# A change to a kernel

A Trainium2 kernel in raw Bass. Each change is traced through the code before it is run; then its result is given, and at the end why.

## The inputs

The reference program's inputs, by name, type and shape:

~~~text
L0_attn_x: float32 [4, 2048, 256]
L0_attn_Wq: float32 [256, 256]
L0_attn_Wk: float32 [256, 256]
L0_attn_Wv: float32 [256, 256]
L0_attn_Wo: float32 [256, 256]
L0_attn_bo: float32 [256]
L0_ffn_w1: float32 [8, 256, 128]
L0_ffn_b1: float32 [8, 128]
L0_ffn_w2: float32 [8, 128, 256]
L0_ffn_b2: float32 [8, 256]
L0_ffn_centroids: float32 [8, 256]
L0_ffn_w_route: float32 [8, 256]
~~~

## The kernel

This version passes the check below. Parts that the changes do not touch are left out, as marked.

~~~python
import math
from collections import namedtuple
from contextlib import ExitStack
import concourse.bass as bass
from concourse import mybir
F32 = mybir.dt.float32
BF16 = mybir.dt.bfloat16
F32R = mybir.dt.float32r
I32 = mybir.dt.int32
ALU = mybir.AluOpType
ACT = mybir.ActivationFunctionType
AX = mybir.AxisListType
P = 128
B, N, D = 4, 2048, 256
H, HD = 16, 16
E, F = 8, 128
CH = 512
NC = N // CH
NCH = B * NC
TT = CH // P
KD = D // P
JH = 4
NG = H // JH
NKB = N // P
R = 3
# ... lines 26 to 28 left out
SIDES = 2
PAIRS = JH // SIDES
ROWS = P // SIDES
# ... lines 32 to 34 left out
AHEAD = 5
GROUPS = B * NG
KEPT = 83968
# ... lines 38 to 40 left out
def done(n):
    return n + 1 + LEAD
def two_before(n):
    return n - 1 + LEAD
def wait_alone(eng, semaphore, value, passed):
    eng.wait_ge(semaphore, value)
    eng.sem_inc(passed, 1)
def where(eng, flag, value):
    return eng.If(eng.value_load(flag[0:1, 0:1], min_val=0, max_val=1) == value)
def layer_kernel(nc, x, wqkv, wo, bo, w1, b1, w2, b2, lowest, cent, wr, cos, sin, tri, causal, head_mask, ident, out):
    ctx = ExitStack()
    with ctx:
        def sb(name, shape, dt=F32):
            return ctx.enter_context(nc.sbuf_tensor(name, shape, dt))
# ... lines 55 to 61 stand in the diff
        last = nc.sbuf_usable_end // 32 * 32
        sb("kept", [P, (KEPT + 64) // 4])
        kept = Area(nc, first, first + KEPT)
        ident_sb = kept("ident_sb", [P, P])
        load_const(nc, ctx, sb, sem, ident, ident_sb)
        bounded = kept("bounded", [1, 1], I32)
        projection = kept.offset
        weights = ExpertWeights(kept, sem)
        weights.inputs(kept)
        chunks = ChunkInputs(Area(nc, weights.inputs_at, first + KEPT), [sem(f"c_att_loaded{u}") for u in range(2)], x,
                             att_dram)
        attend(nc, ctx, Area(nc, projection, first + KEPT), Area(nc, first + KEPT + 64, last), x, wqkv, cos, sin,
               head_mask, tri, causal, ident_sb, bank, bounded, parts_dram, v_dram, att_dram, chunks,
               Area(nc, chunks.end, first + KEPT), weights, (wo, bo, w1, b1, w2, b2, lowest, cent, wr), out)
class Area:
    def __init__(self, nc, offset, end):
        self.nc, self.offset, self.end = nc, offset, end
    def __call__(self, name, shape, dt=F32):
        t = self.nc.alloc_sbuf_tensor_at(name, shape, dt, offset=self.offset)
        self.offset += (4 * math.prod(shape[1:]) + 31) // 32 * 32
        assert self.offset <= self.end, (name, self.offset, self.end)
        return t
def load_const(nc, ctx, sb, sem, ident, ident_sb):
    loaded = sem("ident_loaded")
    with nc.Block() as block:
        @block.sync
# ... lines 88 to 99 stand in the diff
        self.x_sb = [sb(f"c_x_sb{u}", [P, TT, D]) for u in range(2)]
        self.loaded, self.x, self.att_dram, self.end = loaded, x, att_dram, sb.offset
    def load(self, sp, n, u):
        sp.dma_start(self.att_sb[u][:], self.att_dram[bass.ds(n, 1)].rearrange("o (k p) t -> p (o k) t", p=P))\
          .then_inc(self.loaded[u], 16)
        sp.dma_start(self.x_sb[u][:], self.x[bass.ds(n * CH, CH), :].rearrange("(t p) d -> p t d", p=P))\
          .then_inc(self.loaded[u], 16)
LOADS = 2 * SIDES * R + 1
def qk_loads(heads, parts_dram, b, g, t=(slice(0, N), slice(0, N))):
    for to, picked, q in ((heads.q, QPART, 0), (heads.k, KPART, 1)):
        for side in range(SIDES):
            for r, part in enumerate(picked):
                row = side * ROWS + r * HD
                by_head = parts_dram[part, q, bass.ds(b, 1)].rearrange("o (d g j s) t -> s d (o g) j t", g=NG, j=PAIRS, s=SIDES)
                if t[q] is not None:
                    yield (to[row:row + HD, :, t[q]].bitcast(F32),
                           by_head[side, :, bass.ds(g, 1), :, t[q]].rearrange("d o j t -> d (o j) t"))
def load_heads(sp, heads, parts_dram, v_dram, b, g, loaded, queries=slice(0, NC), keys=slice(0, NC)):
    tokens = [None if chunks is None else slice(chunks.start * CH, chunks.stop * CH) for chunks in (queries, keys)]
    for to, source in qk_loads(heads, parts_dram, b, g, tokens):
# ... lines 120 to 126 stand in the diff
        self.wo_sb = [sb(f"c_wo{i}", [P, KD, D], F32R) for i in range(2)]
        self.bo_sb = sb("c_bo", [P, TT, D])
        self.w1_sb = [sb(f"c_w1{i}", [P, KD, E, F], F32R) for i in range(2)]
        self.b1_sb = sb("c_b1", [P, E])
        self.w2_sb = [sb(f"c_w2{i}", [P, E, D], F32R) for i in range(2)]
        self.b2_in = sb("c_b2_in", [3 * E, D])
        self.lowest_sb = sb("c_lowest", [3 * E, 1])
        self.b2_high = sb("c_b2_high", [3 * E, D], F32R)
        self.b2_sb = sb("c_b2", [3 * E, D], F32R)
        self.cent_sb = sb("c_cent", [E, D])
        self.cent_sq = sb("c_cent_sq", [E, D])
        self.cent_n = sb("c_cent_n", [E, 1])
        self.cent_s = sb("c_cent_s", [E, 1])
        self.cent_half = sb("c_cent_half", [E, 1])
        self.wr_sb = sb("c_wr", [E, D])
        self.loaded = sem("c_weights_loaded")
# ... lines 143 to 153 left out
    def load(self, sp, wo, bo, w1, b1, w2, b2, lowest, cent, wr):
# ... lines 155 to 161 left out
        for to, source in transfers:
            sp.dma_start(to, source).then_inc(self.loaded, 16)
        self.count = len(transfers)
    def highs(self, nc, dve):
# ... lines 166 to 169 left out
        dve.wait_ge(self.loaded, 16 * self.count)
# ... lines 171 to 192 left out
class Part:
    def __init__(self, c, kb, at, off, width):
        self.c, self.kb = c, kb
        self.columns, self.queries = slice(at, at + width), slice(off, off + width)
        self.tokens = slice(c * CH + off, c * CH + off + width)
        self.keys = slice(kb * P, (kb + 1) * P)
class Step:
    def __init__(self, g, *parts):
        self.g, self.parts = g, parts
        self.masked = [p.columns.start // P for p in parts if p.kb >= p.c * TT]
def step_order():
    order = []
    def full(c):
        return [Step(g, Part(c, kb, 0, 0, CH)) for kb in range(c * TT)]
# ... lines 207 to 212 left out
    def alternate(diagonal, blocks):
        for i, block in enumerate(blocks):
# ... lines 215 to 231 left out
Q, K, V = 2, 4, 6
UNITS = 8
# ... lines 234 to 238 left out
LATER = NCH - AHEAD
# ... lines 240 to 242 left out
    i, at = place(n)
# ... lines 244 to 257 left out
def attend(nc, ctx, kept, area, x, wqkv, cos, sin, head_mask, tri, causal, ident_sb, bank, bounded, parts_dram, v_dram,
# ... lines 259 to 264 left out
    sums = area("b_sums", [P, CH // (2 * HD)])
# ... lines 266 to 278 left out
    f_var = area("f_var", [P, TT])
    f_rstd = area("f_rstd", [P, TT])
    minus_half = area("f_minus_half", [P, TT])
    qkv_loaded = [sem(f"b_qkv_loaded{u}") for u in range(2)]
    over_first = Area(nc, area.offset, area.end)
    over_both = Area(nc, area.offset, area.end)
    groups = [Heads(area, qkv_loaded[0], 0)]
    over_first.end = area.offset
    over_probs, over_heads = Area(nc, area.offset, area.end), None
    PB = 8
    probs = [area(f"b_probs{i}", [P, 2, CH]) for i in range(PB)]
    over_probs.end = area.offset
    top = Area(nc, area.end - 4 * (2 * PAIRS * N + NKB * JH * 2 * HD), area.end)
    assert area.offset <= top.offset
# ... lines 293 to 299 stand in the diff
    over_both.end = over_probs.end
    opens, experts_run, experts_out_stored = experts(nc, ctx, chunks, weights, ident_sb, bank, out,
                             {"between": between, "kept": behind_chunks, "first": over_first,
                              "probs": Area(nc, over_probs.offset, over_probs.end),
                              "second": Area(nc, over_heads.offset, over_heads.end)})
    unbounded_run = attend_unbounded(nc, ctx, causal, ident_sb, bank, parts_dram, v_dram, att_dram, groups[1], chunks,
                                     over_both)
    homes = (kept, over_probs)
    x_sb = [homes[u](f"a_x{u}", [P, TT, D]) for u in range(2)]
    xn = [homes[u](f"a_xn{u}", [P, TT, D]) for u in range(2)]
    xnT = [[homes[u](f"a_xnT{u}{i}", [P, KD, CH], F32R) for i in range(2)] for u in range(2)]
    over_w_in = Area(nc, over_probs.offset, over_probs.end)
    w_in = over_probs("a_w_in", [P, KD, 3 * D])
    gram = over_probs("a_gram", [P, NT, KD * P])
    head_sb = over_probs("a_head_mask", [P, D])
    homes = (kept, over_heads)
    cosed = [homes[q](f"a_cosed{q}", [P, KD, CH]) for q in range(2)]
    sined = [homes[q](f"a_sined{q}", [P, KD, CH]) for q in range(2)]
# ... lines 318 to 324 stand in the diff
    gram_step = sem("a_gram_step")
    limits_turned = sem("a_limits_turned")
    weights_loaded = sem("a_weights_loaded")
    angles_loaded = [sem(f"a_angles_loaded{c}") for c in range(NC)]
    x_loaded = [sem(f"a_x_loaded{u}") for u in range(2)]
    consts_set = sem("a_consts_set")
    ln_step = sem("a_ln_step")
    var_ready = sem("a_var_ready")
    std_ready = sem("a_std_ready")
    factors_ready = sem("a_factors_ready")
    shift_ready = sem("a_shift_ready")
    xn_ready = sem("a_xn_ready")
    xnT_summed = sem("a_xnT_summed")
    xnT_high_ready = sem("a_xnT_high_ready")
# ... lines 339 to 350 left out
    v_stored = [sem(f"a_v_stored{u}") for u in range(2)]
# ... lines 352 to 358 left out
    unit_read = sem("f_unit_read")
# ... lines 360 to 378 left out
    for n, step in enumerate(steps):
        for part in step.parts:
            first_of.setdefault((step.g, part.c), n)
            last_of[step.g, part.c] = n
    finished = sorted(last_of, key=last_of.get)
    finished_at = {last_of[chunk]: z for z, chunk in enumerate(finished)}
    group_end = [max(last_of[g, c] for c in range(NC)) for g in range(GROUPS)]
# ... lines 386 to 390 left out
    for n, step in enumerate(steps):
        for part in step.parts:
            chunk = step.g, part.c
# ... lines 394 to 402 left out
    def scores_slot(m):
        return slot(ring_at[True, m])
    def unit_slot(j):
        return slot(ring_at[False, j])
    def batch_and_chunk(n):
        return n // NC, n % NC
    def all_out(sp, at):
        for stored in experts_out_stored:
            sp.wait_ge(stored, 16 * ((at + NCH) // 2 + 1))
    with nc.Block() as block:
        @block.sync
        def _(sp):
            def load_x(n, to, loaded):
                sp.dma_start(to[:], x[n * CH:(n + 1) * CH, :].rearrange("(t p) d -> p t d", p=P)).then_inc(loaded, 16)
            def store_v(n, v, stored):
                b, c = batch_and_chunk(n)
                sp.dma_start(v_dram[b, :, :, c * TT:(c + 1) * TT, :].rearrange("p g t r -> p g (t r)"),
                             v[:].rearrange("p g t j r -> p g (t j r)")).then_inc(stored, 16)
            def store_parts(n, q, pair, stored):
                b, c = batch_and_chunk(n)
                for i in range(2):
                    sp.dma_start(parts_dram[i, q, b, :, c * CH:(c + 1) * CH].rearrange("(k p) t -> p k t", p=P),
                                 pair[:, i].bitcast(F32)).then_inc(stored, 16)
            def load_angles(c):
                for to, source in ((cos_sb, cos), (sin_sb, sin)):
                    sp.dma_start(to[:, c * CH:(c + 1) * CH], source[:, c * CH:(c + 1) * CH]).then_inc(angles_loaded[c], 16)
            load_x(0, x_sb[0], x_loaded[0])
            sp.dma_start(w_in[:], wqkv.rearrange("(k p) n -> p k n", p=P)).then_inc(weights_loaded, 16)
            load_x(1, x_sb[1], x_loaded[1])
            load_angles(0)
            sp.dma_start(head_sb[:], head_mask).then_inc(head_loaded, 16)
            load_angles(1)
            sp.wait_ge(xn_ready, 1 + LEAD)
            load_x(2, x_sb[0], x_loaded[0])
# ... lines 437 to 439 left out
            def all_stored(n):
                for u in range(2):
                    count = (n - u + 2) // 2
                    sp.wait_ge(parts_stored[u], 16 * STORES * (count + 1))
                    sp.wait_ge(v_stored[u], 16 * (count + 1))
            for n in range(AHEAD):
                u = n % 2
                for later in ((n + 3, n + 4) if n == 0 else (n + 4,)):
                    if later < AHEAD:
                        sp.wait_ge(xn_ready, done(later - 2))
                        load_x(later, x_sb[later % 2], x_loaded[later % 2])
                if n + 3 == AHEAD:
                    sp.wait_ge(xn_ready, done(AHEAD - 1))
                    load_x(AHEAD, x_sb[0], f_x_loaded)
                if n == 4:
                    all_stored(3)
                    load_heads(sp, groups[0], parts_dram, v_dram, 0, 0, groups[0].loaded, slice(3, 4), slice(2, 4))
                sp.wait_ge(v_ready, done(n))
                store_v(n, v_sb[u], v_stored[u])
# ... lines 459 to 461 left out
                if n == 2:
                    all_stored(1)
                    load_heads(sp, groups[0], parts_dram, v_dram, 0, 0, first_loaded, slice(0, 2), slice(0, 2))
                if n == 3:
                    all_stored(2)
                    load_heads(sp, groups[0], parts_dram, v_dram, 0, 0, second_loaded, slice(2, 3), None)
            def load_later(i):
                sp.wait_ge(f_xn_ready, i)
                load_x(AHEAD + i, x_sb[0], f_x_loaded)
            load_later(1)
            all_stored(AHEAD - 1)
            load_heads(sp, groups[1], parts_dram, v_dram, 0, 1, groups[1].loaded)
            def store_chunk(z):
                g, c = finished[z]
                sp.wait_ge(o_ready, z + 1)
                for j in range(JH):
                    row = (g % NG * JH + j) * HD
                    sp.dma_start(att_dram[g // NG * NC + c, row:row + HD, :],
                                 o_norm[z % 2][j * 2 * HD:j * 2 * HD + HD, :]).then_inc(o_stored[z % 2], 16)
            def load_group(g):
                sp.wait_ge(steps_summed, group_end[g - 2] + 1)
                if g % NG == 0:
                    projected = g + NC - AHEAD
# ... lines 485 to 487 left out
                load_heads(sp, groups[g % 2], parts_dram, v_dram, g // NG, g % NG, groups[g % 2].loaded)
            for n in range(len(steps)):
                g, at = place(n)
                if at == 4 and g == GROUPS - 2:
                    sp.wait_ge(weights.low_ready, 1)
                    for k in range(2):
                        sp.wait_ge(o_stored[k], 16 * JH * (NC * NG // 2))
                    for n in range(2):
                        chunks.load(sp, n, n)
                if at == 5 and g >= 1:
                    store_chunk(NC * g - 1)
# ... lines 499 to 505 left out
                if at == 13:
                    store_chunk(NC * g)
                if at == 18 and g < LATER:
                    sp.wait_ge(f_part_low, 2 * g + 1)
                    store_parts(AHEAD + g, 0, parts[0][0], f_parts_stored[0])
                if at == 22:
                    store_chunk(NC * g + 1)
                if at == 28:
                    store_chunk(NC * g + 2)
                if at == 29 and g + 2 < LATER:
                    load_later(g + 2)
                if at == 31 and g < LATER:
                    sp.wait_ge(unit_read, (g + 1) * UNITS)
                    store_v(AHEAD + g, v_sb[0], f_v_stored)
                if at == 33 and g < LATER:
                    sp.wait_ge(f_part_low, 2 * g + 2)
                    store_parts(AHEAD + g, 1, parts[0][1], f_parts_stored[1])
            store_chunk(len(finished) - 1)
            for k in range(2):
                sp.wait_ge(o_stored[k], 16 * JH * len(finished) // 2)
# ... lines 526 to 534 left out
        def _(pe):
# ... lines 536 to 564 left out
            for n in range(AHEAD):
                u = n % 2
                pe.wait_ge(xnT_ready, done(n))
                for t in range(NT):
# ... lines 569 to 575 left out
                    if t == KD - 1 and n + 1 < AHEAD:
# ... lines 577 to 583 left out
            def slot_free(r):
                if r >= 3:
# ... lines 586 to 588 left out
                    else:
                        pe.wait_ge(unit_read, j + 1)
                elif r >= 1:
                    pe.wait_ge((rot_ready[0], k_read)[r - 1], AHEAD + 1)
            def scores(m):
                n, pair = m // 2, m % PAIRS
                g, parts = steps[n].g, steps[n].parts
                c, kb = parts[0].c, parts[0].kb
                if g == 0 and pair == 0:
# ... lines 598 to 601 left out
                    if c == 2 and kb == c * TT:
# ... lines 603 to 606 left out
                for part in parts:
                    for side in range(SIDES):
                        of = slice(side * ROWS, side * ROWS + R * HD)
                        mm = pe.matmul(scores_slot(m)[:, side, part.columns], k_sb[g % 2][of, pair, part.keys],
                                       q_sb[g % 2][of, pair, part.tokens], start=True, stop=True)
                mm.then_inc(scores_summed, 1)
            def outputs(n):
                g, parts = steps[n].g, steps[n].parts
                if steps[n].masked:
                    pe.wait_ge(probs_masked, masks_by[n + 1])
                else:
                    pe.wait_ge(probs_ready, 2 * n + 2)
                for i, part in enumerate(parts):
                    chunk = g, part.c
                    if first_of[chunk] == n:
                        if freed_by[chunk]:
                            pe.wait_ge(o_copied, freed_by[chunk])
                        else:
                            pe.wait_ge(v_ready, done(AHEAD - 1))
                            if half[chunk] == 1:
                                pe.wait_ge(gram_step, 5)
# ... lines 628 to 634 stand in the diff
                if kind == ROUTE:
                    opens.route_turned(pe, to[:, 0, :])
                elif kind in (P0A, P0B):
                    opens.projected(pe, 0, 0, kind - P0A, to[:, 0, :])
                elif kind == T0:
                    opens.turned(pe, 0, 0, to)
                elif kind == ROUTED0:
                    opens.routed(pe, 0, 0, to[:, 0, :])
                elif kind == BACK0:
                    opens.scored_back(pe, 0, to[:, 0, :])
                elif kind in (P1A, P1B):
                    opens.projected(pe, 1, 1, kind - P1A, to[:, 0, :])
                else:
                    opens.turned(pe, 1, 1, to)
            def unit(j):
                i, kind = j // UNITS, j % UNITS
# ... lines 651 to 655 left out
                if kind < Q:
                    pe.wait_ge(f_xn_ready, i + 1)
                    for t in range(TT):
                        mm = pe.transpose(to[:, 0, t * P:(t + 1) * P], xn[0][:, t, kind * P:(kind + 1) * P], ident_sb[:])
                elif kind < V:
                    pe.wait_ge(unit_read, i * UNITS + Q)
                    mm = qk_column(to[:, 0, :], kind - Q, 0)
                else:
                    for t in range(2):
                        mm = v_rows(to[:, 0, t * D:(t + 1) * D], 2 * (kind - V) + t, 0)
# ... lines 666 to 670 left out
            pe.wait_ge(v_ready, done(AHEAD - 1))
# ... lines 672 to 698 left out
        def _(act):
# ... lines 700 to 707 left out
            def normed(n, u):
                act.wait_ge(factors_ready, n + 1)
                act.wait_ge(xn_ready, done(n) - 1)
                for t in range(TT):
                    ins = nc.scalar.activation(shift[:, t], mv[:, t, 0:1], ACT.Copy, scale=rstd[:, 1, t:t + 1])
                ins.then_inc(shift_ready, 1)
                act.wait_ge(shift_ready, n + 1)
                act.wait_ge(xnT_summed, two_before(n))
                for t in range(TT):
                    ins = nc.scalar.activation(xn[u][:, t], x_sb[u][:, t], ACT.Identity, bias=shift[:, t],
                                               scale=rstd[:, 0, t:t + 1])
                ins.then_inc(xn_ready, 1)
            def turned(n, u):
                act.wait_ge(xnT_summed, done(n))
                nc.scalar.copy(xnT[u][0][:], bank[:, 0:KD, :]).then_inc(xnT_high_ready, 1)
            def high(n, u, q):
                act.wait_ge(rot_ready[q], n + 2)
                nc.scalar.copy(parts[u][q][:, 0], rot[u][q][:]).then_inc(part_high, 1)
# ... lines 726 to 728 left out
            act.wait_ge(consts_set, 4)
            spread(0)
            normed(0, 0)
            spread(1)
            turned(0, 0)
            normed(1, 1)
            spread(2)
            turned(1, 1)
            q_high(0, 0)
            for n in range(AHEAD):
                u = n % 2
                if n + 2 < AHEAD:
                    normed(n + 2, u)
# ... lines 742 to 748 stand in the diff
                if n + 3 < AHEAD:
                    spread(n + 3)
                if n + 2 < AHEAD:
                    turned(n + 2, u)
                if n + 1 < AHEAD:
                    q_high(n + 1, 1 - u)
            act.wait_ge(part_low, done(AHEAD - 2) * 2)
            for m in range(2 * len(steps)):
                act.wait_ge(scores_summed, m + 1)
                if m >= PB:
                    act.wait_ge(steps_summed, (m - PB) // 2 + 1)
                nc.scalar.activation(probs[m % PB][:], scores_slot(m), ACT.Exp, scale=1.0 / HD).then_inc(probs_ready, 1)
                if m % 2 == 1 and place(m // 2) == (GROUPS - 1, 16):
                    opens.exped(act, 0)
                    opens.prepare_act(act)
            act.wait_ge(steps_summed, len(steps))
            experts_run.scalar(act, 0)
            act.wait_ge(gram_step, 8)
            with where(act, bounded, 0):
                unbounded_run.scalar(act)
                experts_run.scalar(act, NCH)
        @block.gpsimd
        def _(pool):
            nc.gpsimd.memset(eps[:], 1e-5).then_inc(consts_set, 1)
            nc.gpsimd.memset(minus_half[:], -0.5).then_inc(consts_set, 1)
# ... lines 774 to 780 stand in the diff
                pool.wait_ge(part_high, n * 2 + q + 1)
                nc.gpsimd.tensor_tensor(parts[u][q][:, 1], rot[u][q][:], parts[u][q][:, 0].bitcast(F32),
                                        ALU.subtract).then_inc(part_low, 1)
            def k_rotated(n, u):
                pool.wait_ge(k_read, n + 2)
                nc.gpsimd.tensor_tensor(rot[u][1][:, 0], cosed[1][:, 0], sined[1][:, 1], ALU.subtract)
                nc.gpsimd.tensor_tensor(rot[u][1][:, 1], cosed[1][:, 1], sined[1][:, 0], ALU.add).then_inc(rot_ready[1], 1)
            pool.wait_ge(weights_loaded, 16)
            nc.gpsimd.tensor_copy(w[0][:], w_in[:]).then_inc(w_high_ready, 1)
            low(0, 0, 0)
            k_rotated(0, 0)
            for n in range(AHEAD):
                u = n % 2
                low(n, u, 1)
                if n + 1 < AHEAD:
                    low(n + 1, 1 - u, 0)
                    k_rotated(n + 1, 1 - u)
            def root(i):
                pool.wait_ge(f_var_ready, i + 1)
                pool.wait_ge(consts_set, 4)
                nc.gpsimd.tensor_tensor(f_rstd[:], f_var[:], minus_half[:], ALU.pow).then_inc(f_rstd_ready, 1)
            def rotated(i, q):
                pool.wait_ge(unit_read, i * UNITS + (K, V)[q])
                if i + q == 0:
                    pool.wait_ge(part_low, done(AHEAD - 1) * 2)
# ... lines 806 to 810 left out
                if i == 0:
                    pool.wait_ge(parts_stored[0], 16 * STORES * ((AHEAD + 1) // 2 + 1))
# ... lines 813 to 820 left out
            def masks(n):
                for m in (2 * n, 2 * n + 1):
                    pool.wait_ge(probs_ready, m + 1)
                    blocks = probs[m % PB][:].rearrange("p s (b q) -> p s b q", q=P)
                    first, last = steps[n].masked[0], steps[n].masked[-1]
                    of = blocks[:, :, first:last + 1:max(last - first, 1), :]
                    nc.gpsimd.tensor_tensor(of, of, tri_sb[:].unsqueeze(2).to_broadcast([P, 2, len(steps[n].masked), P]),
# ... lines 828 to 862 left out
        def _(dve):
# ... lines 864 to 866 left out
            def statistics(n, u):
                dve.wait_ge(x_loaded[u], 16 * (n // 2 + 1))
                for t in range(TT):
                    ins = nc.vector.bn_stats(stats[:, t], x_sb[u][:, t])
                ins.then_inc(ln_step, 1)
                dve.wait_ge(ln_step, n + 1)
                dve.wait_ge(shift_ready, n)
                for t in range(TT):
                    ins = nc.vector.bn_aggr(mv[:, t], stats[:, t])
                ins.then_inc(var_ready, 1)
# ... lines 877 to 884 left out
            def rotate(n, u, q):
                def table(of_angles):
                    c = n % NC
                    return of_angles[:, c * CH:(c + 1) * CH].unsqueeze(1).to_broadcast([P, KD, CH])
                dve.wait_ge(qk_summed, n * 2 + q + 1)
                if q == 0 and n < NC:
# ... lines 891 to 918 left out
            for n in range(AHEAD):
                u = n % 2
                if n + 2 < AHEAD:
# ... lines 922 to 924 left out
                if n + 1 < AHEAD:
                    lows(n + 1, 1 - u)
                if n + 2 < AHEAD:
# ... lines 928 to 930 left out
            def bound():
# ... lines 932 to 938 left out
                nc.vector.tensor_scalar(largest[:, 0:1], within[:, 0:1], (SCORE_BOUND * HD / D) ** 2, None, ALU.is_le)\
# ... lines 940 to 942 left out
            def later_statistics(i):
                dve.wait_ge(f_x_loaded, 16 * (i + 1))
                for t in range(TT):
                    ins = nc.vector.bn_stats(f_stats[:, t], x_sb[0][:, t])
                ins.then_inc(f_ln_step, 1)
                dve.wait_ge(f_ln_step, 2 * i + 1)
                for t in range(TT):
                    ins = nc.vector.bn_aggr(f_mv[:, t], f_stats[:, t])
                ins.then_inc(f_ln_step, 1)
                dve.wait_ge(f_ln_step, 2 * i + 2)
                nc.vector.tensor_scalar(f_var[:], f_mv[:, :, 1], 1e-5, None, ALU.add).then_inc(f_var_ready, 1)
            def later_normed(i):
                dve.wait_ge(f_rstd_ready, i + 1)
                if i == 0:
                    dve.wait_ge(xnT_summed, done(AHEAD - 1))
                else:
                    dve.wait_ge(unit_summed, (i - 1) * UNITS + Q)
                for t in range(TT):
                    ins = nc.vector.tensor_scalar(xn[0][:, t], x_sb[0][:, t], f_mv[:, t, 0:1], f_rstd[:, t:t + 1],
                                                  ALU.subtract, ALU.mult)
                ins.then_inc(f_xn_ready, 1)
            def opening_unit(kind, of):
                if kind == ROUTE:
                    opens.route_read(dve, of[:, 0, :], unit_read)
                elif kind in (P0A, P0B):
                    opens.with_input(dve, 0, 0, kind - P0A, of[:, 0, :], unit_read)
                elif kind == T0:
                    opens.spread(dve, 0, 0, of, unit_read, LATER * UNITS + T0 + 1)
                elif kind == ROUTED0:
                    opens.scores_read(dve, 0, of[:, 0, :], unit_read)
                elif kind == BACK0:
                    opens.gate(dve, 0, 0, 2, of[:, 0, :])
                    opens.scored(dve, 0, unit_read)
                elif kind in (P1A, P1B):
                    opens.with_input(dve, 1, 1, kind - P1A, of[:, 0, :], unit_read)
                else:
                    opens.spread(dve, 1, 1, of, unit_read, LATER * UNITS + T1 + 1)
            def opening(i, at):
# ... lines 981 to 985 left out
                if first and at == 30:
                    opens.statistics(dve, 0, 0, unit_read, LATER * UNITS + P0B + 1)
# ... lines 988 to 1002 left out
                if second and at == 23:
                    opens.statistics(dve, 1, 1, unit_read, LATER * UNITS + P1B + 1)
# ... lines 1005 to 1008 left out
            def unit(j):
                i, kind = j // UNITS, j % UNITS
                of = unit_slot(j)
                if i >= LATER:
                    opening_unit(j - LATER * UNITS, of)
                    return
                dve.wait_ge(unit_summed, j + 1)
                if kind < Q:
                    nc.vector.tensor_copy(xnT[0][0][:, kind], of[:, 0, :]).then_inc(f_xnT_high, 1)
                    dve.wait_ge(f_xnT_high, i * KD + kind + 1)
                    nc.vector.tensor_tensor(xnT[0][1][:, kind], of[:, 0, :], xnT[0][0][:, kind].bitcast(F32), ALU.subtract)\
                      .then_inc(unit_read, 1)
                elif kind < V:
                    q, t = (kind - Q) // KD, (kind - Q) % KD
                    c = (AHEAD + i) % NC
                    if t == 0:
                        dve.wait_ge(f_rot_ready, 2 * i + q)
                    nc.vector.tensor_tensor(cosed[0][:, t], of[:, 0, :], cos_sb[:, c * CH:(c + 1) * CH], ALU.mult)
                    nc.vector.tensor_tensor(sined[0][:, t], of[:, 0, :], sin_sb[:, c * CH:(c + 1) * CH], ALU.mult)\
                      .then_inc(unit_read, 1)
                else:
                    a = kind - V
                    if kind == V:
                        if i == 0:
# ... lines 1033 to 1039 stand in the diff
                k = z % 2
                dve.wait_ge(steps_summed, last_of[g, c] + 1)
                nc.vector.transpose(o_sb[k][:], bank[:, 6 + half[g, c], :]).then_inc(o_copied, 1)
                dve.wait_ge(o_copied, z + 1)
                by_token = o_sb[k][:].rearrange("p (b r) -> p b r", r=2 * HD)
                nc.vector.reciprocal(sums[:].unsqueeze(2), by_token[:, :, HD:HD + 1]).then_inc(norm_step, 1)
                dve.wait_ge(norm_step, 2 * z + 1)
                nc.vector.tensor_tensor(by_token[:, :, 0:HD], by_token[:, :, 0:HD],
                                        sums[:].unsqueeze(2).to_broadcast([P, CH // (2 * HD), HD]), ALU.mult)\
                  .then_inc(norm_step, 1)
                dve.wait_ge(norm_step, 2 * z + 2)
                if z >= 2:
                    dve.wait_ge(o_stored[k], 16 * JH * (z // 2))
                nc.vector.transpose(o_norm[k][:], o_sb[k][:]).then_inc(o_ready, 1)
            later_statistics(0)
# ... lines 1055 to 1063 left out
                    later_statistics(i + 1)
                if at == 27 and i + 1 < LATER:
                    later_normed(i + 1)
                if at == 12 and i == LATER + 1:
                    weights.highs(nc, dve)
                if at == 12 and i == LATER + 2:
                    weights.lows(nc, dve)
                opening(i, at)
            normalise(len(finished) - 1)
            experts_run.vector(dve, 0)
            dve.wait_ge(gram_step, 8)
            with where(dve, bounded, 0):
                unbounded_run.vector(dve)
                experts_run.vector(dve, NCH)
# ... lines 1078 to 1084 stand in the diff
    minus_top = sb("g_minus_top", [P, 1])
    probs = sb("g_probs", [P, N])
    probsT = sb("g_probsT", [P, N])
    o_sb = sb("g_o", [2 * HD, P])
    sums = sb("g_sums", [2 * HD, P])
    o_norm = sb("g_on", [2 * HD, P])
    passed = sem("g_passed")
    causal_loaded = sem("g_causal_loaded")
    qkv_loaded = sem("g_qkv_loaded")
    scores_summed = sem("g_scores_summed")
    scores_masked = sem("g_scores_masked")
    top_found = sem("g_top_found")
    top_negated = sem("g_top_negated")
    probs_ready = sem("g_probs_ready")
# ... lines 1099 to 1106 left out
    GT = JH * NKB
    def over_tiles(eng, group, tile):
        with eng.Fori(0, B) as b:
            with eng.Fori(0, NG) as g:
                i = b * NG + g
                group(b, g, i)
                for j in range(JH):
                    for c in range(NC):
                        for s in range(TT):
                            tile(b, g, j, c, s, i * GT + j * NKB + c * TT + s)
    def none(b, g, i):
        pass
    def sync(sp):
        sp.dma_start(causal_sb[:], causal).then_inc(causal_loaded, 16)
        sp.sem_inc(o_stored, 16)
        def load(b, g, i):
# ... lines 1123 to 1129 stand in the diff
            wait_alone(sp, o_ready, n + 1, passed)
            sp.dma_start(att_dram[bass.ds(b * NC + c, 1), bass.ds(g * JH * HD + j * HD, HD), s * P:(s + 1) * P]
                         .rearrange("o d t -> (o d) t"), o_norm[0:HD, :]).then_inc(o_stored, 16)
        over_tiles(sp, load, store)
        sp.wait_ge(o_stored, 16 * (B * NG * GT + 1))
        for n in range(2):
            chunks.load(sp, n, n)
    def tensor(pe):
        def loaded(b, g, i):
            wait_alone(pe, qkv_loaded, 16 * LOADS * (i + 1), passed)
        def tile(b, g, j, c, s, n):
            of = slice(j % SIDES * ROWS, j % SIDES * ROWS + R * HD)
            for k in range(NC):
                mm = pe.matmul(bank[:, k, :], q_sb[of, j // SIDES, c * CH + s * P:c * CH + (s + 1) * P],
                               k_sb[of, j // SIDES, k * CH:(k + 1) * CH], start=True, stop=True)
            mm.then_inc(scores_summed, 1)
            pe.wait_ge(probs_ready, n + 1)
            for k in range(NKB):
                mm = pe.transpose(bank[:, k // TT, k % TT * P:(k % TT + 1) * P], probs[:, k * P:(k + 1) * P],
                                  ident_sb[:])
# ... lines 1150 to 1156 stand in the diff
    def scalar(act):
        def tile(b, g, j, c, s, n):
            act.wait_ge(top_negated, n + 1)
            nc.scalar.activation(probs[:], scores[:], ACT.Exp, bias=minus_top[:, 0:1]).then_inc(probs_ready, 1)
            act.wait_ge(probs_turned, n + 1)
            nc.scalar.copy(probsT[:].rearrange("p (k t) -> p k t", k=NC), bank[:, 0:NC, :])\
              .then_inc(probsT_ready, 1)
        over_tiles(act, none, tile)
    def vector(dve):
        dve.wait_ge(causal_loaded, 16)
        def tile(b, g, j, c, s, n):
            wait_alone(dve, scores_summed, n + 1, passed)
            nc.vector.scalar_tensor_tensor(
                out=scores[:].rearrange("p (k t) -> p k t", k=NC), in0=bank[:, 0:NC, :], scalar=1.0 / HD,
                in1=causal_sb[:, N - P - s * P - c * CH:2 * N - P - s * P - c * CH].rearrange("p (k t) -> p k t", k=NC),
# ... lines 1172 to 1177 left out
            nc.vector.tensor_copy(o_sb[:], bank[0:2 * HD, 4, 0:P]).then_inc(o_copied, 1)
            wait_alone(dve, o_copied, n + 1, passed)
            nc.vector.stream_shuffle(sums[:], o_sb[:], [HD + r % HD for r in range(2 * HD)])\
# ... lines 1181 to 1188 left out
def experts(nc, ctx, chunks, weights, ident_sb, bank, out, areas):
# ... lines 1190 to 1195 left out
    sb = areas["between"]
# ... lines 1197 to 1211 left out
    kept = sb("c_kept", [P, TT, E])
# ... lines 1213 to 1216 left out
    homes = (areas["kept"], areas["first"])
    att = [[homes[u](f"c_att{u}{i}", [P, KD, CH], F32R) for i in range(2)] for u in range(2)]
    x2 = [homes[u](f"c_x2{u}", [P, TT, D]) for u in range(2)]
    xn = [homes[u](f"c_xn{u}", [P, TT, D]) for u in range(2)]
    sb = areas["first"]
    xnT32 = [sb(f"c_xnT32{u}", [P, KD, CH]) for u in range(2)]
    xnT = [[sb(f"c_xnT{u}{i}", [P, KD, CH], F32R) for i in range(2)] for u in range(2)]
    sb = areas["probs"]
# ... lines 1225 to 1231 left out
    att_loaded = chunks.loaded
    out_stored = [sem(f"c_out_stored{u}") for u in range(2)]
    consts_set = sem("c_consts_set")
# ... lines 1235 to 1270 left out
    def over_chunks(eng, at, body, apart=1):
# ... lines 1272 to 1280 left out
    def prepare_pool(pool):
        nc.gpsimd.memset(minus_half[:], -0.5).then_inc(consts_set, 1)
        nc.gpsimd.memset(half[:], 0.5).then_inc(consts_set, 1)
# ... lines 1284 to 1298 left out
    def route_read(dve, of, read):
        dve.wait_ge(routeT_summed, 1)
        dve.wait_ge(route_ready, 1)
        nc.vector.tensor_copy(route[:, :, 0:2 * E], of[:, 0:KD * 2 * E].rearrange("p (k e) -> p k e", k=KD))\
# ... lines 1303 to 1322 left out
    def with_input(dve, n, u, half_of, of, read):
# ... lines 1324 to 1326 left out
        nc.vector.tensor_tensor(tiles, of.rearrange("p (b d) -> p b d", b=2), tiles, ALU.add).then_inc(read, 1)
    def statistics(dve, n, u, read, count):
        dve.wait_ge(read, count)
        for t in range(TT):
            ins = nc.vector.bn_stats(stats[:, t], x2[u][:, t])
        ins.then_inc(ln_step, 1)
    def roots(pool, n):
        pool.wait_ge(consts_set, 2)
# ... lines 1335 to 1337 left out
    def norm(dve, n, u, stage):
# ... lines 1339 to 1343 left out
        if stage in (1, 2):
            dve.wait_ge(x2_ready, n + 1)
            for t in HALVES[stage - 1]:
                ins = nc.vector.bn_stats(stats[:, t], x2[u][:, t])
            if stage == 2:
                ins.then_inc(ln_step, 1)
        if stage == 3:
            wait_alone(dve, ln_step, n * LN_STEPS + 1, passed)
            for t in range(TT):
                ins = nc.vector.bn_aggr(mv[:, t], stats[:, t])
            ins.then_inc(ln_step, 1)
# ... lines 1355 to 1360 left out
        if stage in (4, 5):
            for t in HALVES[stage - 4]:
                ins = nc.vector.tensor_scalar(xn[u][:, t], x2[u][:, t], mv[:, t, 0:1], rstd[:, t:t + 1],
                                              ALU.subtract, ALU.mult)
        if stage == 5:
            ins.then_inc(xn_ready, 1)
# ... lines 1367 to 1375 left out
    def spread(dve, n, u, of, read, count):
        dve.wait_ge(xnT_summed, done(n))
        nc.vector.tensor_copy(xnT32[u][:], of).then_inc(read, 1)
# ... lines 1379 to 1389 left out
    def scores_read(dve, n, of, read):
        dve.wait_ge(scoresT_summed, n + 1)
        nc.vector.tensor_copy(scoresT[:], of[:, 0:P]).then_inc(scoresT_ready, 1)
# ... lines 1393 to 1397 left out
    def gate(dve, n, u, stage, of=None):
        def link(ins):
            ins.then_inc(gate_step, 1)
# ... lines 1401 to 1411 left out
        if stage == 2:
            dve.wait_ge(scores_summed, n + 1)
            link(nc.vector.tensor_copy(scored[:], of[:, P:2 * P].rearrange("p (t e) -> p t e", t=TT)[:, :, 0:2 * E]))
        if stage == 3:
            for t in range(TT):
                ins = nc.vector.scalar_tensor_tensor(out=logits[:, t], in0=scored[:, t, 0:E],
                                                     scalar=length[u][:, t:t + 1],
                                                     in1=scored[:, t, E:2 * E], op0=ALU.mult, op1=ALU.add)
            link(ins)
        if stage == 4:
            for t in range(TT):
                ins = nc.vector.max(top[:, t], logits[:, t])
            link(ins)
        if stage == 5:
            link(nc.vector.tensor_tensor(shifted[:], logits[:], top[:, :, 0:1].to_broadcast([P, TT, E]), ALU.subtract))
        if stage == 6:
            link(nc.vector.tensor_tensor(kept[:], logits[:], top[:, :, 1:2].to_broadcast([P, TT, E]), ALU.is_ge))
        if stage == 7:
            dve.wait_ge(exps_ready, n + 1)
            link(nc.vector.tensor_tensor(kept[:], kept[:], exps[:], ALU.mult))
        if stage == 8:
            link(nc.vector.tensor_reduce(total[:], kept[:], AX.X, ALU.add))
        if stage == 9:
            link(nc.vector.reciprocal(total[:], total[:]))
        if stage == 10:
            nc.vector.tensor_tensor(gates[u][:], kept[:], total[:].unsqueeze(2).to_broadcast([P, TT, E]),
# ... lines 1438 to 1462 left out
    def sync(sp, at):
# ... lines 1464 to 1471 left out
        def body(i, u, chunk, n, ahead):
# ... lines 1473 to 1477 left out
            sp.dma_start(out[bass.ds(chunk * CH, CH), :].rearrange("(t p) d -> p t d", p=P), y[u][:])\
              .then_inc(out_stored[u], 16)
        over_chunks(sp, at, body, apart=2)
# ... lines 1481 to 1542 left out
    def scalar(act, at):
        def att_highs(n, i, u):
            act.wait_ge(att_loaded[u], 32 * (i + 1))
            act.wait_ge(o_summed, 2 * (n - 1))
            nc.scalar.copy(att[u][0][:], att_sb[u][:]).then_inc(att_high, 1)
        def spread_out(n, u):
            act.wait_ge(xnT_summed, done(n))
            nc.scalar.copy(xnT[u][0][:], bank[:, 4:4 + KD, :]).then_inc(xnT_high_ready, 1)
            nc.scalar.copy(xnT32[u][:], bank[:, 4:4 + KD, :]).then_inc(xnT_high_ready, 1)
        def scores_out(n):
            act.wait_ge(scoresT_summed, n + 1)
            nc.scalar.copy(scoresT[:], bank[:, 2, 0:P]).then_inc(scoresT_ready, 1)
        def hidden(n, e):
# ... lines 1556 to 1561 left out
            nc.scalar.copy(hid[0][:, e, :], hid32[e % HB][:]).then_inc(hid_high, 1)
# ... lines 1563 to 1574 left out
        def body(i, u, chunk, n, ahead):
            for e in range(E):
# ... lines 1577 to 1580 left out
                if e == 0:
                    act.wait_ge(gatesT_summed, n + 1)
                    nc.scalar.copy(gatesT[:], bank[0:3 * E, 2, :]).then_inc(gatesT_ready, 1)
# ... lines 1584 to 1616 left out
    def vector(dve, at):
# ... lines 1618 to 1621 left out
        def add(n, i, u, m):
# ... lines 1623 to 1626 left out
            if e < E:
                for t in (2 * a, 2 * a + 1):
                    ins = nc.vector.scalar_tensor_tensor(
# ... lines 1630 to 1632 left out
            else:
                if a == 0:
                    dve.wait_ge(out_stored[u], 16 * (i + 1))
                ins = nc.vector.tensor_tensor(y[u][:, 2 * a:2 * a + 2],
                                              bank[:, Y_BANKS[m % 3], :].rearrange("p (b d) -> p b d", b=2),
                                              acc[u][:, 2 * a:2 * a + 2], ALU.add)
            ins.then_inc(y_added, 1)
# ... lines 1640 to 1663 left out
def kernel(**inputs):
# ... lines 1665 to 1669 left out
    inv_freq = (np.float32(1.0) / np.power(np.float32(10000.0), np.arange(0, HD, 2, dtype=np.float32) / np.float32(HD)))
# ... lines 1671 to 1674 left out
    halves = np.arange(D).reshape(H, HD // 2, 2).transpose(2, 1, 0).ravel()
    tri = (np.arange(P)[None, :] >= np.arange(P)[:, None]).astype(np.float32)
    causal = np.where(np.arange(2 * N - P)[None, :] - (N - P) <= np.arange(P)[:, None], 0.0, -10000.0).astype(np.float32)
    arrays = {
        "x": f("L0_attn_x").reshape(B * N, D),
# ... lines 1680 to 1689 left out
    aps = {k: nc.dram_tensor(k, a.shape, mybir.dt.from_np(a.dtype), kind="ExternalInput").ap() for k, a in arrays.items()}
    out = nc.dram_tensor("out", (B * N, D), F32, kind="ExternalOutput").ap()
    layer_kernel(nc, **aps, out=out)
    r = run_bass_kernel_spmd(nc, [arrays], core_ids=[0])
    return r.results[0]["out"].reshape(B, N, D)
~~~

## The check

Each version is built for the chip and then run in the instruction-level simulator with its race detector on. The run must end, and the outputs must be finite and agree with the reference within bounds. A version can fail by a data race, a semaphore race, a deadlock, NaN or inf, wrong values, a read of memory that it has not written, or a refusal by the build. The simulator fills memory that was never written with NaN and refuses most reads of bytes that still belong to an earlier tile.

## Change 1, to the kernel above

~~~diff
--- before.py
+++ after.py
@@ -55,7 +55,7 @@
         def sem(name):
             return ctx.enter_context(nc.semaphore(name))
         parts_dram = nc.dram_tensor("parts_dram", (2, 2, B, D, N), F32, kind="Internal").ap()
-        v_dram = nc.dram_tensor("v_dram", (B, P, NG, NKB, JH * 2 * HD), F32, kind="Internal").ap()
+        v_dram = nc.dram_tensor("v_dram", (B, P, NG, NKB, JH * HD), F32, kind="Internal").ap()
         att_dram = nc.dram_tensor("att_dram", (NCH, D, CH), F32, kind="Internal").ap()
         bank = ctx.enter_context(nc.psum_tensor("bank", [P, 8, CH], F32))
         first = (nc.sbuf_base + 31) // 32 * 32
@@ -88,12 +88,19 @@
         def _(sp):
             sp.dma_start(ident_sb[:], ident).then_inc(loaded, 16)
             sp.wait_ge(loaded, 16)
+VALUES = NKB * JH * HD
 class Heads:
     def __init__(self, sb, loaded, u):
         self.q = sb(f"b_q{u}", [P, PAIRS, N], F32R)
         self.k = sb(f"b_k{u}", [P, PAIRS, N], F32R)
-        self.v = sb(f"b_v{u}", [P, NKB, JH, 2 * HD])
+        self.v = sb(f"b_v{u}", [P, 2 * VALUES])
+        self.ones = self.v[:, VALUES:VALUES + HD]
         self.loaded = loaded
+    def blocks(self, blocks):
+        return self.v[:, blocks.start * JH * HD:blocks.stop * JH * HD]
+    def values(self, kb, j):
+        at = (kb * JH + j) * HD
+        return self.v[:, at:2 * VALUES - at].rearrange("p (a r) -> p a r", a=2)[:, :, 0:HD]
 class ChunkInputs:
     def __init__(self, sb, loaded, x, att_dram):
         self.att_sb = [sb(f"c_att_sb{u}", [P, KD, CH]) for u in range(2)]
@@ -120,7 +127,7 @@
         sp.dma_start(to, source).then_inc(loaded, 16)
     if keys is not None:
         blocks = slice(keys.start * TT, keys.stop * TT)
-        sp.dma_start(heads.v[:, blocks].rearrange("p k j r -> p (k j r)"),
+        sp.dma_start(heads.blocks(blocks),
                      v_dram[b, :, g, blocks].rearrange("p k r -> p (k r)")).then_inc(loaded, 16)
 class ExpertWeights:
     def __init__(self, sb, sem):
@@ -293,7 +300,7 @@
     between = Area(nc, area.offset, top.offset)
     over_heads = Area(nc, top.offset, top.end)
     groups.append(Heads(top, qkv_loaded[1], 1))
-    q_sb, k_sb, v_heads = [h.q for h in groups], [h.k for h in groups], [h.v for h in groups]
+    q_sb, k_sb, v_heads = [h.q for h in groups], [h.k for h in groups], [h.values for h in groups]
     w = [kept(f"a_w{i}", [P, KD, 3 * D], F32R) for i in range(2)]
     cos_sb = kept("cos_sb", [P, N])
     sin_sb = kept("sin_sb", [P, N])
@@ -318,7 +325,7 @@
     rot = [[kept("a_rot00", [P, KD, CH]), over_heads("a_rot01", [P, KD, CH])],
            [over_w_in("a_rot10", [P, KD, CH]), over_heads("a_rot11", [P, KD, CH])]]
     parts = [[homes[u](f"a_parts{u}{q}", [P, 2, KD, CH], F32R) for q in range(2)] for u in range(2)]
-    v_sb = [homes[u](f"a_v{u}", [P, NG, TT, JH, 2 * HD]) for u in range(2)]
+    v_sb = [homes[u](f"a_v{u}", [P, NG, TT, JH, HD]) for u in range(2)]
     passed = sem("a_passed")
     head_loaded = sem("a_head_loaded")
     gram_summed = sem("a_gram_summed")
@@ -628,7 +635,7 @@
                     more = any(later.c == part.c for later in parts[i + 1:])
                     for j in range(JH):
                         mm = pe.matmul(bank[2 * HD * j:2 * HD * (j + 1), 6 + half[chunk], part.queries],
-                                       v_heads[g % 2][:, part.kb, j, :], probs[(2 * n + j // 2) % PB][:, j % 2, part.columns],
+                                       v_heads[g % 2](part.kb, j), probs[(2 * n + j // 2) % PB][:, j % 2, part.columns],
                                        start=(first_of[chunk] == n), stop=(last_of[chunk] == n and not more))
                 mm.then_inc(steps_summed, 1)
             def opening_unit(kind, to):
@@ -742,7 +749,7 @@
                 act.wait_ge(v_summed, n + 1)
                 act.wait_ge(v_stored[u], 16 * (n // 2 + 1))
                 for a in range(2):
-                    ins = nc.scalar.copy(v_sb[u][:, :, 2 * a:2 * a + 2, :, 0:HD],
+                    ins = nc.scalar.copy(v_sb[u][:, :, 2 * a:2 * a + 2],
                                          bank[:, 6 + a, :].rearrange("p (t g j d) -> p g t j d", t=2, g=NG, j=JH))
                 ins.then_inc(v_ready, 1)
                 high(n, u, 1)
@@ -774,7 +781,7 @@
             pool.sem_inc(part_low, LEAD * 2)
             pool.sem_inc(rot_ready[1], 1)
             for u in range(2):
-                nc.gpsimd.memset(v_sb[u][:, :, :, :, HD:2 * HD], 1.0).then_inc(consts_set, 1)
+                nc.gpsimd.memset(groups[u].ones, 1.0).then_inc(consts_set, 1)
                 pool.sem_inc(parts_stored[u], 16 * STORES)
                 pool.sem_inc(v_stored[u], 16)
             def low(n, u, q):
@@ -1033,7 +1040,7 @@
                             dve.wait_ge(v_stored[0], 16 * ((AHEAD + 1) // 2 + 1))
                         else:
                             dve.wait_ge(f_v_stored, 16 * i)
-                    nc.vector.tensor_copy(v_sb[0][:, :, 2 * a:2 * a + 2, :, 0:HD],
+                    nc.vector.tensor_copy(v_sb[0][:, :, 2 * a:2 * a + 2],
                                           of[:, 0, :].rearrange("p (t g j d) -> p g t j d", t=2, g=NG, j=JH)).then_inc(unit_read, 1)
             def normalise(z):
                 g, c = finished[z]
@@ -1078,7 +1085,7 @@
 def attend_unbounded(nc, ctx, causal, ident_sb, bank, parts_dram, v_dram, att_dram, heads, chunks, sb):
     def sem(name):
         return ctx.enter_context(nc.semaphore(name))
-    q_sb, k_sb, v_sb = heads.q, heads.k, heads.v
+    q_sb, k_sb = heads.q, heads.k
     causal_sb = sb("g_causal", [P, 2 * N - P])
     scores = sb("g_scores", [P, N])
     top = sb("g_top", [P, 1])
@@ -1123,7 +1130,7 @@
             wait_alone(sp, o_stored, 16 * (i * GT + 1), passed)
             for to, source in qk_loads(heads, parts_dram, b, g):
                 sp.dma_start(to, source).then_inc(qkv_loaded, 16)
-            sp.dma_start(v_sb[:].rearrange("p k j r -> p (k j r)"),
+            sp.dma_start(heads.blocks(slice(0, NKB)),
                          v_dram[bass.ds(b, 1), :, bass.ds(g, 1)].rearrange("o p e k r -> (o p e) (k r)"))\
               .then_inc(qkv_loaded, 16)
         def store(b, g, j, c, s, n):
@@ -1150,7 +1157,7 @@
             mm.then_inc(probs_turned, 1)
             pe.wait_ge(probsT_ready, n + 1)
             for k in range(NKB):
-                mm = pe.matmul(bank[0:2 * HD, 4, 0:P], v_sb[:, k, j, :], probsT[:, k * P:(k + 1) * P],
+                mm = pe.matmul(bank[0:2 * HD, 4, 0:P], heads.values(k, j), probsT[:, k * P:(k + 1) * P],
                                start=(k == 0), stop=(k == NKB - 1))
             mm.then_inc(o_summed, 1)
         over_tiles(pe, loaded, tile)
~~~

### Trace

1. The hunks, in the diff's order.
   - `v_dram`'s last dimension goes from 128 to `JH * HD` = 64.
   - `VALUES` = 16·4·16 = 1024 is added. `Heads.v` becomes `[P, 2048]`, with `ones` at 1024:1040 and the helpers `blocks` and `values`.
   - `load_heads` writes `heads.blocks(blocks)`.
   - `v_heads` now holds the `values` methods.
   - `v_sb[u]` becomes `[P, NG, TT, JH, HD]`.
   - The attention matmul's stationary operand becomes `v_heads[g % 2](part.kb, j)`.
   - The ScalarE copy into `v_sb` drops its last slice.
   - The Pool memset moves from `v_sb[u]` to `groups[u].ones`, with the same `consts_set` increment.
   - The VectorE copy into `v_sb[0]` drops its last slice.
   - `attend_unbounded` uses `heads.blocks` for its load and `heads.values` for its matmul.

2. Operand arithmetic. `at = (kb * JH + j) * HD`, and the slice is `at:2 * VALUES - at`. Its length is 2048 − 2·at, split as a=2 with r = 1024 − at.
   - kb=0, j=0: at=0, r=1024, so the two runs are 0:16 and 1024:1040.
   - kb=7, j=2: at=480, r=544, so they are 480:496 and 480+544=1024:1040.
   - kb=15, j=3: at=1008, r=16, so they are 1008:1024 and 1024:1040.

   The second run is always `ones`, and r never falls below 16.

3. Legality of that operand. It has partitions from dim 0, then step/count (1024−at, 2) and (1, 16), which is 32 columns. The output is 32 partitions at `2 * HD * j`, so the counts agree. The largest step, 1024 elements, is below the 16-bit limit that the Trainium skill's SBUF page gives for step fields, and later dims move along the partition, as that page states. The tile's row is 2048 elements, so nothing runs past it. The data stays fp32. The skill states the general operand form as a start and several step/count pairs, and nothing in it restricts a stationary fp32 operand to one free run.

4. Output meaning. Columns 0..15 are values and 16..31 are ones, so output rows 16..31 hold sums. `normalise` reads `by_token[:, :, HD:HD + 1]` and the unbounded path shuffles from `HD + r % HD`. Both match.

5. DMA shapes. `store_v` sends 4 groups of TT·64 = 256 floats on both sides. For keys `slice(0, 2)`, `load_heads` has blocks 0..8, destination 0:512 and source 8·64 = 512. For keys `slice(2, 4)` the destination is 512:1024. For a whole group it is 0:1024. The unbounded load is 128 × 1024 on both sides. No load touches 1024:1040.

6. Copies into `v_sb`. For a=0 and a=1 the destination is [128, 4, 2, 4, 16], with the same dims as the bank view "p g t j d". Every element of `v_sb` is covered by the two copies before `v_ready`, and on the later path by the V units before `store_v` after `unit_read`. The PSUM side is unchanged.

7. Does a projection buffer share `groups[1].ones`? `top` spans 4·(2·2·2048 + 2048) = 40960 bytes: q 0..16384, k 16384..32768, v 32768..40960. `ones` is at 36864..36928.

   `over_heads` starts at the same base. `a_cosed1` and `a_sined1` end at 8192, `a_rot01` and `a_rot11` at 16384. The two `a_parts1q`, 8192 bytes each, end at 32768. `v_sb[1]` is now 4096 bytes and ends at 36864, exactly where `ones` begins. Before the change `v_sb[1]` took 8192 bytes and filled the area to 40960, so no omitted allocation can follow it there without having failed the old assertion. The suspicion closes in bytes.

8. Does anything share `groups[0].ones` during projection? `groups[0]` is in `area`, ahead of the probs and below `top`. The visible projection homes are `kept`, `over_probs` and `over_heads`, none over it. `over_first` is for the experts, and `over_both` serves the unbounded run. The early loads into `groups[0]` write only 0:1024.

9. Who orders the memset before the first PE read? Pool increments `consts_set` for eps, minus_half and the two `ones`, which makes 4. ScalarE runs `act.wait_ge(consts_set, 4)` before any `normed` or V copy, hence before its `v_ready` increments. `outputs` on a chunk's first use of the accumulator has `pe.wait_ge(v_ready, done(AHEAD - 1))`. For later groups the same queue has already passed that wait. The memset is therefore finished first, for both heads.

10. Could a load of blocks 8..15 race with a PE read of kb < 8? `values(0, 0)` has a bounding range over 0:1040, while its bytes are only 0:16 and 1024:1040, so no byte is shared. Whether a detector by bounding range would complain is tested by the passing code. The load of keys 1024:2048 for both pairs has an envelope 1024:4096, which covers pair 1's keys 0:1023, readable by PE in group 0 after the first load. That interleaving already passes, so strided envelopes do not count as access.

11. Reload for later groups. `load_group` waits `steps_summed` for `group_end[g - 2] + 1` and then rewrites 0:1024 only. `ones` stays from the start, and PE reading it beside a load to the same tile has no conflict. Groups 14 and 15 are the last users. The experts' "first" and "second" areas then span those tiles, as they spanned the whole v tiles before. The openings' order against the last group is unchanged.

12. `kept`. `v_sb[0]` loses 4096 bytes at its end and its start is unmoved. Any allocation behind it is in lines left out. `Heads` keeps 8192 bytes for v, so `top` and its assertion are unchanged.

13. The unbounded path. It runs under `bounded == 0`, after `experts_run` at 0, with `groups[1]`. The experts own "second", which is the whole of `top`. The old load refilled the ones from `v_dram`; the new one refills 0:1024 only. If a "second" buffer reaches byte 36864, the ones columns hold stale expert data. The allocations in "second" are left out. The branch is entered when the gram bound exceeds `SCORE_BOUND`. Nothing printed shows that the check's inputs do so, and the bounded branch's result does not depend on it.

14. Weighing. The main path closes in addresses, shapes and ordering. The riskiest new access is PE's read of `groups[1].ones`, closed by `v_sb[1]` ending at 36864 and by `act.wait_ge(consts_set, 4)` ahead of `v_ready`. The remaining risk is the unbounded branch, which would fail the check if exercised and if a "second" buffer reaches byte 36864. A pass is forecast.

Verdict before the run: it passes the check (chance of passing: 79 in 100).

### Result

The version was refused by the build.

~~~text
AssertionError: matmul: the stationary operand (lhsT) lowers to [[2048, 128], [1024, 2], [1, 16]], which must be a [K, M] pattern with exactly one free dimension (got 3 dims including the partition dim); slice or rearrange lhsT so its free dims merge (the compiler back end: "RHS AP can only have one free dimension")
  line 73, in layer_kernel: attend(nc, ctx, Area(nc, projection, first + KEPT), Area(nc, first + KEPT + 64, last), x, wqkv, cos, sin,
  line 541, in attend: @block.tensor
  line 686, in _: outputs(n - 1)
  line 637, in outputs: mm = pe.matmul(bank[2 * HD * j:2 * HD * (j + 1), 6 + half[chunk], part.queries],
~~~

## Trying a fix

Step 3 of the trace passed an operand that the builder refuses. At line 637 `outputs` gives `pe.matmul` the stationary operand `v_heads[g % 2](part.kb, j)`. The changed line `return self.v[:, at:2 * VALUES - at]...` in `values` brings this about: for `at` = 0 it yields [2048, 128] for the partitions, then [1024, 2] from the values to the ones and [1, 16] inside each run. Two free dims cannot merge, and the stationary side may have one. `attend_unbounded` calls the same helper. A repair needs 32 columns at one step with ones still outside the loads. Storing values by `d`, 64 apart, with ones in the second half gives [64, 32] and keeps ones clear of `v_sb[1]`. Interleaving ones would overlap that buffer. The unbounded path can also refill the ones, in case the experts' area overwrites them.

~~~diff
--- before.py
+++ after.py
@@ -56,5 +56,5 @@
             return ctx.enter_context(nc.semaphore(name))
         parts_dram = nc.dram_tensor("parts_dram", (2, 2, B, D, N), F32, kind="Internal").ap()
-        v_dram = nc.dram_tensor("v_dram", (B, P, NG, NKB, JH * HD), F32, kind="Internal").ap()
+        v_dram = nc.dram_tensor("v_dram", (B, P, NG, HD, NKB * JH), F32, kind="Internal").ap()
         att_dram = nc.dram_tensor("att_dram", (NCH, D, CH), F32, kind="Internal").ap()
         bank = ctx.enter_context(nc.psum_tensor("bank", [P, 8, CH], F32))
@@ -89,17 +89,15 @@
             sp.dma_start(ident_sb[:], ident).then_inc(loaded, 16)
             sp.wait_ge(loaded, 16)
-VALUES = NKB * JH * HD
 class Heads:
     def __init__(self, sb, loaded, u):
         self.q = sb(f"b_q{u}", [P, PAIRS, N], F32R)
         self.k = sb(f"b_k{u}", [P, PAIRS, N], F32R)
-        self.v = sb(f"b_v{u}", [P, 2 * VALUES])
-        self.ones = self.v[:, VALUES:VALUES + HD]
+        self.v = sb(f"b_v{u}", [P, 2 * HD, NKB * JH])
+        self.ones = self.v[:, HD:2 * HD, :]
         self.loaded = loaded
     def blocks(self, blocks):
-        return self.v[:, blocks.start * JH * HD:blocks.stop * JH * HD]
+        return self.v[:, 0:HD, blocks.start * JH:blocks.stop * JH]
     def values(self, kb, j):
-        at = (kb * JH + j) * HD
-        return self.v[:, at:2 * VALUES - at].rearrange("p (a r) -> p a r", a=2)[:, :, 0:HD]
+        return self.v[:, :, kb * JH + j]
 class ChunkInputs:
     def __init__(self, sb, loaded, x, att_dram):
@@ -129,5 +127,5 @@
         blocks = slice(keys.start * TT, keys.stop * TT)
         sp.dma_start(heads.blocks(blocks),
-                     v_dram[b, :, g, blocks].rearrange("p k r -> p (k r)")).then_inc(loaded, 16)
+                     v_dram[b, :, g, :, blocks.start * JH:blocks.stop * JH]).then_inc(loaded, 16)
 class ExpertWeights:
     def __init__(self, sb, sem):
@@ -326,5 +324,5 @@
            [over_w_in("a_rot10", [P, KD, CH]), over_heads("a_rot11", [P, KD, CH])]]
     parts = [[homes[u](f"a_parts{u}{q}", [P, 2, KD, CH], F32R) for q in range(2)] for u in range(2)]
-    v_sb = [homes[u](f"a_v{u}", [P, NG, TT, JH, HD]) for u in range(2)]
+    v_sb = [homes[u](f"a_v{u}", [P, NG, HD, TT, JH]) for u in range(2)]
     passed = sem("a_passed")
     head_loaded = sem("a_head_loaded")
@@ -424,6 +422,6 @@
             def store_v(n, v, stored):
                 b, c = batch_and_chunk(n)
-                sp.dma_start(v_dram[b, :, :, c * TT:(c + 1) * TT, :].rearrange("p g t r -> p g (t r)"),
-                             v[:].rearrange("p g t j r -> p g (t j r)")).then_inc(stored, 16)
+                sp.dma_start(v_dram[b, :, :, :, c * TT * JH:(c + 1) * TT * JH].rearrange("p g d k -> p (g d) k"),
+                             v[:].rearrange("p g d t j -> p (g d) (t j)")).then_inc(stored, 16)
             def store_parts(n, q, pair, stored):
                 b, c = batch_and_chunk(n)
@@ -750,6 +748,7 @@
                 act.wait_ge(v_stored[u], 16 * (n // 2 + 1))
                 for a in range(2):
-                    ins = nc.scalar.copy(v_sb[u][:, :, 2 * a:2 * a + 2],
-                                         bank[:, 6 + a, :].rearrange("p (t g j d) -> p g t j d", t=2, g=NG, j=JH))
+                    for t in range(2):
+                        ins = nc.scalar.copy(v_sb[u][:, :, :, 2 * a + t, :],
+                                             bank[:, 6 + a, t * D:(t + 1) * D].rearrange("p (g j d) -> p g d j", g=NG, j=JH))
                 ins.then_inc(v_ready, 1)
                 high(n, u, 1)
@@ -1041,6 +1040,8 @@
                         else:
                             dve.wait_ge(f_v_stored, 16 * i)
-                    nc.vector.tensor_copy(v_sb[0][:, :, 2 * a:2 * a + 2],
-                                          of[:, 0, :].rearrange("p (t g j d) -> p g t j d", t=2, g=NG, j=JH)).then_inc(unit_read, 1)
+                    for t in range(2):
+                        ins = nc.vector.tensor_copy(v_sb[0][:, :, :, 2 * a + t, :],
+                                                    of[:, 0, t * D:(t + 1) * D].rearrange("p (g j d) -> p g d j", g=NG, j=JH))
+                    ins.then_inc(unit_read, 1)
             def normalise(z):
                 g, c = finished[z]
@@ -1132,5 +1133,5 @@
                 sp.dma_start(to, source).then_inc(qkv_loaded, 16)
             sp.dma_start(heads.blocks(slice(0, NKB)),
-                         v_dram[bass.ds(b, 1), :, bass.ds(g, 1)].rearrange("o p e k r -> (o p e) (k r)"))\
+                         v_dram[bass.ds(b, 1), :, bass.ds(g, 1)].rearrange("o p e d k -> (o p e) d k"))\
               .then_inc(qkv_loaded, 16)
         def store(b, g, j, c, s, n):
@@ -1172,4 +1173,6 @@
     def vector(dve):
         dve.wait_ge(causal_loaded, 16)
+        dve.wait_ge(qkv_loaded, 16 * LOADS)
+        nc.vector.memset(heads.ones, 1.0)
         def tile(b, g, j, c, s, n):
             wait_alone(dve, scores_summed, n + 1, passed)
~~~

Both matmuls now take 32 columns at step 64, one free dimension. Tile sizes are unchanged: ones in `groups[1]` fill bytes 36864 to 40960, just past `v_sb[1]`, and the memsets keep the `consts_set` count. Each copy has three free dims after the split by `t`. New risks are the strided DMA runs of 64 and 128 bytes, interleaved loads beside PE reads, and the unbounded memset, whose DVE order rests partly on left-out lines. A pass is more likely than not. Chance of passing: 77 in 100.

The patched version passed the check.

The run confirms that the one-step operand builds and the check passes; the patched version was not run on a chip. The patch cures the fault for the check. It gives up the one shared run of 16 ones: they now fill 1024 columns. `v_dram` and `v_sb` stay halved. The allocations in "second" are left out, so the memset in `attend_unbounded` guards against an overwrite that the printed code does not show, and no run tested that hunk alone.

## Why change 1 failed

The deciding rule comes from the message: a matmul's stationary operand must lower to a [K, M] pattern with exactly one free dimension. What protected the line before was the interleaved layout: `v_heads[g % 2][:, part.kb, j, :]` was one contiguous run of 32, values and ones together.

On a chip. The build refuses this version, so no program exists and nothing reaches a chip.

The trace in hindsight. Step 3 went wrong. It had the right pattern and accepted it because "nothing in it restricts a stationary fp32 operand to one free run". That took the general operand form as permission for every operand role and closed the step on the absence of a rule. The 16-bit step bound and the partition rule it cited do not decide how many free dims a stationary operand may have. The code showed the change in kind: the old operand had one free dim, and the new one has two that merge only for the last block and head. Step 14 then named the read of `groups[1].ones`, a matter of overlap and ordering, as the riskiest access and passed over the operand form, so its statement that the main path closes in shapes and its forecast of a pass are false.

Step 7 holds, and the patched version rests on it: `v_sb[1]` ends where its ones begin. Step 13's doubt about the unbounded branch is met by a memset there. Whether the check enters that branch, or the experts ever write those bytes, is not shown.

To carry over. When a change alters the slice passed as a matmul's stationary operand, or the layout of the tile it is cut from, write out its lowered pattern for the first, a middle and the last index, and check that the free dims merge into exactly one.
